# A change to a kernel

A Trainium2 kernel in raw Bass for eight cores. Each change is traced through the code before it is run; then its result is given, and at the end why.

## The inputs

From the reference program:

~~~python
kernel_name = 'mk_recurrent_d1_jaxref_2048_bf96e6'
def setup_inputs(seed: int = 0):
    np.random.seed(seed)
    _w = jnp.asarray
    def _L0_attn_setup():
        import jax, jax.numpy as jnp
        import numpy as np
        NUM_HEADS = 16
        ROPE_BASE = 10000.0
        def build_rope_cache(seq_len, n_elem):
            theta = 1.0 / ROPE_BASE ** (jnp.arange(0, n_elem, 2, dtype=jnp.float32) / n_elem)
            idx_theta = jnp.outer(jnp.arange(seq_len, dtype=jnp.float32), theta)
            return jnp.stack([jnp.cos(idx_theta), jnp.sin(idx_theta)], axis=-1)
        def apply_rope(x, rope):
            B, H, T, D = x.shape
            xt = x.transpose(0, 2, 1, 3)
            xs = xt.reshape(B, T, H, D // 2, 2)
            rc = rope[:T].reshape(1, T, 1, D // 2, 2)
            cos, sin = (rc[..., 0], rc[..., 1])
            x0, x1 = (xs[..., 0], xs[..., 1])
            out = jnp.stack([x0 * cos - x1 * sin, x1 * cos + x0 * sin], axis=-1)
            return out.reshape(B, T, H, D).transpose(0, 2, 1, 3)
        key = jax.random.key(seed)
        k1, k2, k3 = jax.random.split(key, 3)
        B, T, C = (2, 2048, 2048)
        x = jax.random.normal(k1, (B, T, C), dtype=jnp.float32)
        w_atten = jax.random.normal(k2, (3 * C, C), dtype=jnp.float32) * (1.0 / np.sqrt(C))
        w_proj = jax.random.normal(k3, (C, C), dtype=jnp.float32) * (1.0 / np.sqrt(C))
        return {'x': x, 'w_atten': w_atten, 'w_proj': w_proj}
    _L0_attn_in = _L0_attn_setup()
    def _L0_ffn_setup():
        import jax, jax.numpy as jnp
        import numpy as np
        def _sparsify_2to4(h):
            B, S, I = h.shape
            g = h.reshape(B, S, I // 4, 4)
            a = jnp.abs(g)
            _, idx = jax.lax.top_k(a, 2)
            pos = jnp.arange(4)
            mask = (pos == idx[..., 0:1]) | (pos == idx[..., 1:2])
            return (g * mask.astype(g.dtype)).reshape(B, S, I)
        key = jax.random.key(seed)
        k1, k2, k3, k4 = jax.random.split(key, 4)
        B, S, H, I = (4, 2048, 2048, 8192)
        x = jax.random.normal(k1, (B, S, H), dtype=jnp.float32)
        w_gate = jax.random.normal(k2, (H, I), dtype=jnp.float32) / np.sqrt(H)
        w_up = jax.random.normal(k3, (H, I), dtype=jnp.float32) / np.sqrt(H)
        w_down = jax.random.normal(k4, (I, H), dtype=jnp.float32) / np.sqrt(I)
        return {'x': x, 'w_gate': w_gate, 'w_up': w_up, 'w_down': w_down}
    _L0_ffn_in = _L0_ffn_setup()
    _d = {
        "L0_attn_x": _L0_attn_in["x"],
        "L0_attn_w_atten": _L0_attn_in["w_atten"],
        "L0_attn_w_proj": _L0_attn_in["w_proj"],
        "L0_ffn_w_gate": _L0_ffn_in["w_gate"],
        "L0_ffn_w_up": _L0_ffn_in["w_up"],
        "L0_ffn_w_down": _L0_ffn_in["w_down"],
    }
    _x0 = _d["L0_attn_x"]
    _d["L0_attn_x"] = jax.random.normal(jax.random.fold_in(jax.random.key(seed), 1), (4, 2048, 2048), dtype=_x0.dtype)
    del _x0
    return _d
~~~

## The kernel

This version passes the check below. Parts that the changes do not touch are left out, as marked.

~~~python
import numpy as np
import ml_dtypes
from contextlib import ExitStack
import concourse.bass as bass
import concourse.mybir as mybir
from concourse.bass_utils import run_bass_kernel_spmd
F32 = mybir.dt.float32
BF16 = mybir.dt.bfloat16
ALU = mybir.AluOpType
AF = mybir.ActivationFunctionType
B, T, C, H, D, I = 4, 2048, 2048, 16, 128, 8192
NF = C // 128
NG = H // 2
NGB = I // 512
NGU = 8 * NGB
NA = 6 * NG
NFP = 4
NPIECE = NA + 16 + NGU + 64
WIDE = 1152
EARLY = 128 + 8 * WIDE
SCALE = float(1.0 / np.sqrt(128.0))
LN_EPS = 1e-5
class Arena:
    def __init__(self, ap, cols):
        self.ap = ap
        self.cols = cols
        self.ptr = 0
        self.marks = []
    def alloc(self, f32cols, dtype=F32):
        f32cols = int(f32cols)
        a = self.ptr
        assert a + f32cols <= self.cols, f"arena overflow {a}+{f32cols}>{self.cols}"
        self.ptr = a + f32cols
        v = self.ap[:, a:a + f32cols]
        if dtype == BF16:
            v = v.bitcast(BF16)
        return v
    def mark(self):
        self.marks.append(self.ptr)
    def release(self):
        self.ptr = self.marks.pop()
SEMS = [
    "dFL", "dID", "dMK", "dRC", "dRS", "v_const",
    "dX0", "dX1", "dX2", "dX3", "v_bs", "v_ba", "a_ln", "a_rs", "v_mn", "a_bn", "v_nx", "a_nx", "p_xt", "a_xe",
    *[f"dA{i}" for i in range(7)], *[f"dB{i}" for i in range(8)],
    "p_u", "a_u", "dSW0", "dSW1", "a_sw", "dT0", "dT1", "dT2", "v_t1", "v_t2", "v_ro",
    "p_s", "v_mx", "v_nm", "a_ex", "v_rc", "v_nr", "p_pv", "a_y",
    "dYS", "dYL0", "dYL1", "p_pj", "dXI0", "dXI1", "dXI2", "dXI3", "v_c1", "v_c2",
    "p_gt", "p_up", "a_si", "v_h", "a_hb",
    "v_T", "v_gs", "p_w", "a_s1", "a_m5g", "a_s2", "a_g1", "a_g2", "v_c22", "v_c12", "v_h0", "v_h1",
    "v_sp", "v_fs", "dHB", "dHF", *[f"dF{i}" for i in range(12)],
    "v_ws", "p_m", "a_m5", "v_e", "v_y", "v_ue", "v_uc", "v_vy", "v_v12", "v_v21", "v_vd", "v_12", "v_21",
    "a_g", "dOUT",
]
NROUND = 32
ND = 3
LAST = 63
WS0 = 4 * (LAST + 1 - ND)
SETS = [(0, 1, 2, 6), (3, 4, 5, 7)]
BANK_OF = {1: 0, 2: 0, 6: 1, 3: 1, 7: 2, 4: 2, 5: 3}
SUM_OF = {5: 0, 6: 1, 7: 2, 3: 3}
PRODUCT_OF_GSUM = [5, 6, 7, 3]
NWS = 6
PRODUCTS = [("s", 0, 0, True), ("r", 1, 1, True), ("s", 1, 2, True), ("r", 0, 0, False),
            ("s", 2, 1, False), ("s", 3, 2, False), ("s", 4, 3, True)]
PRODUCT_OF_SUM = [0, 2, 4, 5, 6]
SUMS = [((0, 0), (0, 1), ALU.add), ((0, 0), (1, 1), ALU.add), ((1, 0), (1, 1), ALU.add),
        ((0, 1), (1, 1), ALU.subtract), ((1, 0), (0, 0), ALU.subtract)]
FORM_SUMS = [((1, 0), (0, 0), ALU.subtract), ((0, 0), (1, 1), ALU.add), ((0, 1), (1, 1), ALU.subtract),
             ((1, 0), (1, 1), ALU.add), ((0, 0), (0, 1), ALU.add)]
FORM_AT = [5, 0, 1, 2, 6, 3, 4]
PIECE_OF = {("k", 0): 0, ("q", 0): 1, ("k", 1): 4, ("q", 1): 5}
class Plan:
    def __init__(self, p):
# ... lines 75 to 77 left out
        self.nb = self.own // 128
        self.nw = H * self.nb
        self.nln = 16 if p else 9
        self.keys = 128 * self.nln
        self.nt = 2 if p else 3
        self.tw = self.own // self.nt
        self.qt = [(i * self.tw, self.tw) for i in range(self.nt)]
        self.kt = [(i * 384, 384) for i in range(3)] + ([(1152, 448), (1600, 448)] if p else [])
        self.vt = [list(range(2 * i, min(2 * i + 2, self.nln))) for i in range((self.nln + 1) // 2)]
        self.ahead = p == 0
        self.npe = 2 if self.ahead else 1
        self.npb = 3
        self.npt = 5 if self.ahead else 3
        self.pvlag = 4 if self.ahead else 3
        self.npv = 2
        self.order = [0, 1, 2, 4, 5, 6, 7, 3, 8] if self.ahead else list(range(self.nb))
        self.banks = [[0, 2, 0, 3, 2, 0, 2, 0, 0], [3, 0, 2, 0, 0, 2, 0, 2, 1]] if self.ahead else [[0] * self.nb] * 2
        self.lag = 2 if self.ahead else 1
        self.nraw = self.lag + 1
        self.nfill = 2 * self.nt
        self.nra = 6 if p else 7
        self.nrb = 8 if p else 6
        self.npair = ND * self.nt
        self.th = self.own // 2
        self.nh = 1 if p else 2
        self.sw = self.th // self.nh
# ... lines 104 to 152 left out
        self.rope_no = {u: r for r, u in enumerate(self.ropes)}
        self.last_unit = [max(u for u, un in enumerate(self.units[:self.nqkv]) if un[0] == n // 6 and
                              (n % 6 in (2, 3) if un[1] == "v" else PIECE_OF[un[1], un[2]] == n % 6))
                          for n in range(NA)]
# ... lines 157 to 161 left out
    def products(self):
        self.stream = []
        for R in range(ND, LAST + 1):
            if self.nh == 2:
                self.stream += [(R, k, j) for k in (1, 5, 6, 2, 7, 3, 4) for j in range(2)]
            else:
                self.stream += [(R, 1, 0)] if R == ND else []
                self.stream += [(R, k, 0) for k in (5, 6, 2, 7, 3)]
                self.stream += [(R + 1, 1, 0)] if R < LAST else []
                self.stream += [(R, 4, 0)]
        self.count = {x: n + 1 for n, x in enumerate(self.stream)}
    def sub(self, R, j):
        return (R - ND) * self.nh + j
    def spans(self, t):
        out, at = [], t * self.tw
        while at < (t + 1) * self.tw:
            end = min((t + 1) * self.tw, (at // self.th + 1) * self.th)
            out.append((at // self.th, at % self.th, (end - 1) % self.th + 1, at - t * self.tw))
            at = end
        return out
    def rows_done(self, gb):
        return self.npair + self.sub(4 * gb + 3, self.nh - 1) + 1
    def bank(self, r, slot):
        return 2 * slot + (r % 2 if self.nh == 1 else 0)
    def matmuls(self, u):
        g, kind, h2, t = self.units[u]
        if kind == "v":
            return 16 * len(self.vt[t]), 256
        if kind in ("gate", "up"):
            return 16, self.tw
        return 16, (self.kt if kind == "k" else self.qt)[t][1]
    def block(self, w):
        return self.order[w % self.nb]
    def blocks(self, w):
        return self.nln - self.nb + self.block(w) + 1
    def scores_at(self, w):
        return 512 * self.banks[w // self.nb % 2][self.block(w)]
    def windows(self):
        stream = [(u, mi, self.matmuls(u)[1]) for u in range(self.nstart, len(self.units))
                  for mi in range(self.matmuls(u)[0])]
        total = sum(s[2] for s in stream)
        want = [60 + self.blocks(w) if self.ahead else 27 + self.blocks(w) for w in range(self.nw)]
        if self.p:
            want = [x if w < self.nb * (H - 1) else 0.65 * x for w, x in enumerate(want)]
# ... lines 206 to 209 left out
        for w in range(self.nw + 1):
            two = []
            for share in ((0.5, 0.5) if self.ahead else (0.3, 0.7)):
                if w < self.nw:
                    due += share * want[w] / sum(want) * total
                part = []
                while pos < len(stream) and spent + stream[pos][2] / 2 <= due + 0.001:
                    u, mi, cols = stream[pos]
                    if part and part[-1][0] == u:
                        part[-1] = (u, part[-1][1], mi + 1)
                    else:
# ... lines 221 to 228 left out
            for u in ended[0] + ended[1]:
                slot_of[u] = w
        assert pos == len(stream)
        for w in range(self.nw):
            for u in self.needed(w):
                assert slot_of[u] <= w - 1 - self.lag, (self.p, w, u, slot_of[u])
            assert slot_of[self.value_unit(w)] <= w + self.pvlag - 1, (self.p, w)
    def needed(self, w):
        h, j = w // self.nb, self.block(w)
        end = 128 * self.blocks(w)
        out = [self.no[h // 2, "k", h % 2, t] for t, (c0, _) in enumerate(self.kt) if c0 < end]
        return out + [self.no[h // 2, "q", h % 2, t] for t, (c0, _) in enumerate(self.qt) if c0 < 128 * (j + 1)]
    def value_unit(self, w):
        return self.no[w // self.nb // 2, "v", 0, (self.blocks(w) - 1) // 2]
PLANS = [Plan(0), Plan(1)]
class Buffers:
    def __init__(self, A, P):
        KB = 256
        own, tw, th, w = P.own, P.tw, P.th, P.sw
        A.ptr = KB // 2
        XN = A.ptr
        self.xn_own = A.alloc(8 * own, BF16).rearrange("p (c x) -> p c x", x=own)
        YALL = A.ptr
        self.yav = A.alloc(8 * own, BF16).rearrange("p (c x) -> p c x", x=own)
        A.ptr = YALL
        x_at = [EARLY, EARLY + 8 * KB, EARLY + 16 * KB, YALL if P.p else EARLY + 24 * KB]
        self.x_nat = [A.ap[:, a:a + 8 * KB] for a in x_at]
        A.ptr = max(x_at) + 8 * KB
        RING = max(A.ptr, YALL + 8 * own)
        assert P.p == 0 or YALL + 8 * own + 2 * w <= RING
        A.ptr = RING
        self.ringA = [A.alloc(4 * KB, BF16) for _ in range(P.nra)]
        half, kw = P.keys // 2, max(x for _, x in P.kt)
        def three(n, cols):
            return [A.alloc(cols, BF16) for _ in range(n)]
        def values_of(cols):
            return A.alloc(cols, BF16).rearrange("p (j d) -> p j d", d=256)
        if P.p:
            self.rcos, self.rsin = three(2, half)
            self.kh, self.qh = three(3, half), three(3, own // 2)
            self.vg = [values_of(128 * P.nln) for _ in range(2)]
        else:
            self.kh, self.raw = three(3, half), three(P.nraw, kw // 2)
            self.mk, self.id = three(2, 64)
            vg1 = values_of(128 * P.nln)
            self.qh = three(3, own // 2)
            self.rcos, = three(1, half)
        PEXP = A.ptr
        self.pexp = [A.alloc(P.keys) for _ in range(P.npe)]
        self.pbf = three(P.npb, half)
        PT = A.ptr
        self.pT = [v.rearrange("p (k x) -> p k x", x=128) for v in three(P.npt, half)]
        if P.p:
            self.mk, self.id = three(2, 64)
            self.raw = three(P.nraw, kw // 2)
        else:
            self.vg = [values_of(128 * P.nln), vg1]
            self.rsin, = three(1, half)
        self.xsw = three(P.nraw, kw // 2)
        self.t1 = A.alloc(kw)
        self.t2 = A.alloc(kw)
        if P.p:
            self.xn_other = A.alloc(36 * KB, BF16).rearrange("p (c x) -> p c x", x=WIDE)
        ATT_END = A.ptr
        A.ptr = PEXP if P.p else PT
        self.xb = [A.alloc(4 * KB, BF16) for _ in range(2)]
        def by_half(v, rows):
            return [v[:, i * rows * th:(i + 1) * rows * th].rearrange("p (r x) -> p r x", x=th) for i in range(2)]
        A.ptr = YALL
        odd_q, odd_h = by_half(A.alloc(4 * own), 4), by_half(A.alloc(2 * own, BF16), 4)
        self.hs = by_half(A.alloc(2 * own, BF16), 4)
        A.ptr = RING
        self.ringB = [A.alloc(4 * KB, BF16) for _ in range(P.nrb)]
        HILO = A.ptr
# ... lines 303 to 306 left out
        QE = A.ptr
# ... lines 308 to 310 left out
        HBE = A.ptr
# ... lines 312 to 314 left out
        SG = A.ptr
# ... lines 316 to 320 left out
        H = A.ptr
# ... lines 322 to 326 left out
        FS = A.ptr
# ... lines 328 to 330 left out
        keep = [A.ap[:, FS + i * tw:FS + (i + 1) * tw] for i in range(2 * P.nfill)]
        assert FS + 2 * P.nfill * tw <= A.ptr and (P.p or ATT_END <= FS)
        self.graw = keep[0::2]
        self.uraw = keep[1::2]
        T1, T2, QE1 = T0 + 4 * th, T0 + 8 * th, QE + 4 * th
        if P.p:
            E = A.ptr
# ... lines 338 to 342 left out
        A.ptr = QE
        self.y_back = A.alloc(8 * own, BF16).rearrange("p (c x) -> p c x", x=own)
        A.ptr = T0 + 8 * th
        self.x_in = [A.alloc(own) for _ in range(4)]
        A.ptr = XN
        self.acc = [A.alloc(own) for _ in range(NF)]
        assert A.ptr <= RING
        self.e = A.ap[:, SG:SG + th]
        self.y = A.ap[:, SG + th:SG + 2 * th]
        self.m5 = m5[:, 0:th]
def build_nc():
    nc = bass.Bass("TRN2", target_bir_lowering=False)
    which = nc.dram_tensor("which", [1, 1], mybir.dt.int32, kind="ExternalInput").ap()
    xN = nc.dram_tensor("xN", [T, C], F32, kind="ExternalInput").ap()
    xT = nc.dram_tensor("xT", [C, WIDE], F32, kind="ExternalInput").ap()
    wqkv = nc.dram_tensor("wqkv", [NA, 128, 2048], F32, kind="ExternalInput").ap()
    wp = nc.dram_tensor("wp", [16, 128, 2048], F32, kind="ExternalInput").ap()
    wgu = nc.dram_tensor("wgu", [NGU, 128, 2048], F32, kind="ExternalInput").ap()
    wd = nc.dram_tensor("wd", [64, 128, 2048], F32, kind="ExternalInput").ap()
    ropeC = nc.dram_tensor("ropeC", [128, T], BF16, kind="ExternalInput").ap()
    ropeS = nc.dram_tensor("ropeS", [128, T], BF16, kind="ExternalInput").ap()
    ident = nc.dram_tensor("ident", [128, 128], BF16, kind="ExternalInput").ap()
    mask = nc.dram_tensor("mask", [128, 128], BF16, kind="ExternalInput").ap()
    out = nc.dram_tensor("out", [C, WIDE], F32, kind="ExternalOutput").ap()
    d_y = nc.dram_tensor("d_y", [128, 16 * WIDE], BF16).ap()
    d_F = nc.dram_tensor("d_F", [28 * 128, 4 * WIDE], BF16).ap()
    d_Fv = d_F.rearrange("(g f p) x -> p g f x", f=7, p=128)
    st = ExitStack()
    ARENA_COLS = 53120
    arena_t = st.enter_context(nc.sbuf_tensor("arena", [128, ARENA_COLS], F32))
    A = Arena(arena_t.ap(), ARENA_COLS)
# ... lines 374 to 382 left out
    rc = [A.alloc(1) for _ in range(2)]
    flag = A.alloc(1).bitcast(mybir.dt.int32)
    assert A.ptr <= 128
    BUFFERS = [Buffers(A, P) for P in PLANS]
    nc.const_aps.register(F32, LN_EPS, eps_c[:, 0:1])
    psum = st.enter_context(nc.psum_tensor("ps", [128, 8 * 512], F32)).ap()
    ps = [psum[:, i * 512:(i + 1) * 512] for i in range(8)]
    psX = [v[:].bitcast(BF16).rearrange("p (c x) -> p c x", x=128) for v in ps]
    psB = psum.rearrange("p (b x) -> p b x", x=512)
    S = {name: st.enter_context(nc.semaphore(name)) for name in SEMS}
    def wait_piece(e, P, n):
        if n < NA:
            e.wait_ge(S[f"dA{n % P.nra}"], 32 * (n // P.nra + 1))
        else:
            e.wait_ge(S[f"dB{(n - NA) % P.nrb}"], 16 * ((n - NA) // P.nrb + 1))
    def wait_bank(e, P, bank):
        if bank < 6:
            m = max(x for x in range(P.npair) if x % 3 == bank // 2) if P.p == 0 or bank >= 2 else -1
            if m >= P.nfill:
                e.wait_ge(S["v_h" if bank % 2 else "a_si"], m + 1)
            else:
                e.wait_ge(S["a_ex"], P.nw)
        else:
            e.wait_ge(S["a_y"], P.nw)
    def wait_piece_free(e, P, n):
        b = n - NA
        if b < 0:
            e.wait_ge(S["p_u"], P.last_unit[n] + 1)
        elif b < NFP:
            e.wait_ge(S["p_u"], P.nqkv + 2 * (P.nt * (b // 2) + P.nt - 1) + b % 2 + 1)
        elif b < 2 * ND:
            e.wait_ge(S["p_up" if b % 2 else "p_gt"], P.nt * (b // 2 + 1) - P.nfill)
        elif b < NGU:
            e.wait_ge(S["v_gs"], 4 * (b // 2 - ND) + (3 if b % 2 else 4))
            e.wait_ge(S["p_w"], P.count[b // 2, 4 if b % 2 else 2, P.nh - 1])
        elif b < NGU + 64:
            r = (b - NGU) // 2
            e.wait_ge(S["v_ws"], 5 * r + 5)
            e.wait_ge(S["p_m"], 7 * r + 4)
        else:
            e.wait_ge(S["p_pj"], P.nt * (b - NGU - 63))
    def prog_sync(e, P, M):
        def swap(r):
            u = P.ropes[r]
            cols = P.matmuls(u)[1]
            e.wait_ge(S["a_u"], u + 1)
            if r >= P.nraw:
                e.wait_ge(S["v_t2"], r - P.nraw + 1)
            b = r % P.nraw
            e.dma_start(out=M.xsw[b][0:64, 0:cols], in_=M.raw[b][64:128, 0:cols]).then_inc(S[f"dSW{b}"], 16)
            e.dma_start(out=M.xsw[b][64:128, 0:cols], in_=M.raw[b][0:64, 0:cols]).then_inc(S[f"dSW{b}"], 16)
# ... lines 434 to 443 left out
        def turn(w):
            n = P.blocks(w)
            e.wait_ge(S["v_nr"], w + 1)
            if w >= P.npt:
                e.wait_ge(S["p_pv"], w - P.npt + 1)
            e.dma_start_transpose(out=M.pT[w % P.npt][:, 0:n, :],
                                  in_=M.pbf[w % 3][:, 0:128 * n]).then_inc(S[f"dT{w % 3}"], 16)
        for w in range(P.nw):
            if not P.ahead:
                for u in P.early[w] + P.late[w]:
                    if u in P.rope_no:
# ... lines 455 to 458 left out
        def load_form(n):
            g, k, b = n // 7, n % 7, P.form_slot[n]
            before = P.form_before[n]
            if before is not None:
                e.wait_ge(S["p_m"], 7 * (8 * (before // 7) + 7) + before % 7 + 1)
            e.dma_start(out=M.form[b].rearrange("p c x -> p (c x)"),
                        in_=d_Fv[:, g, FORM_AT[k], 0:8 * P.th]).then_inc(S[f"dF{b}"], 16)
        def store_plain(gb):
            g, c0, c1 = gb // 4, gb % 4 * 2 * P.th, (gb % 4 + 1) * 2 * P.th
            e.wait_ge(S["v_sp"], 16 * (gb + 1))
            e.dma_start(out=d_Fv[:, g, 5, c0:c1].rearrange("p (c x) -> p c x", x=P.th),
                        in_=M.hs[1][:, 2:4, :]).then_inc(S["dHB"], 16)
            e.dma_start(out=d_Fv[:, g, 6, c0:c1].rearrange("p (c x) -> p c x", x=P.th),
                        in_=M.hs[0][:, 0:2, :]).then_inc(S["dHB"], 16)
        def store_sums(gb):
            g, c0, c1 = gb // 4, gb % 4 * 2 * P.th, (gb % 4 + 1) * 2 * P.th
            e.wait_ge(S["v_fs"], 5 * (gb + 1))
            e.dma_start(out=d_Fv[:, g, 0:5, c0:c1],
                        in_=M.fs.rearrange("p f c x -> p f (c x)")).then_inc(S["dHF"], 16)
# ... lines 478 to 513 left out
        def load_x(f):
            e.dma_start(out=M.x_in[f % 4][:], in_=xT[f * 128:(f + 1) * 128, 0:P.own]).then_inc(S[f"dXI{f % 4}"], 16)
        for half in range(2):
            e.wait_ge(S["p_m"], P.y_after[half])
            e.dma_start(out=M.y_back[:, 8 * half:8 * half + 8, :].rearrange("p c x -> p (c x)"),
                        in_=d_y[:, 8 * half * P.own:8 * (half + 1) * P.own]).then_inc(S[f"dYL{half}"], 16)
        for f in range(4):
            e.wait_ge(S["p_m"], P.x_after[f])
# ... lines 522 to 529 left out
    def prog_tensor(e, P, M):
        def xn(tok, cols, f):
            if tok >= P.tok0:
                return M.xn_own[:, f, tok - P.tok0:tok - P.tok0 + cols]
            return M.xn_other[:, f, tok:tok + cols]
        def steps(part):
            for u, m0, m1 in part:
# ... lines 537 to 549 left out
                elif kind == "v":
                    if m0 == 0:
                        wait_piece(e, P, 6 * g + 2)
                        wait_piece(e, P, 6 * g + 3)
                    wv = [M.ringA[(6 * g + 2 + i) % P.nra][:].rearrange("p (c d) -> p c d", d=256) for i in range(2)]
                    for mi in range(m0, m1):
                        tc, f = P.vt[t][mi // NF], mi % NF
                        if g == 0 and f == 0:
                            e.wait_ge(S["a_xe"], 2 * (tc + 1))
                        mm = e.matmul(bank[:, (mi // NF) * 256:(mi // NF + 1) * 256], xn(tc * 128, 128, f),
                                      wv[f // 8][:, f % 8, :], start=(f == 0), stop=(f == NF - 1))
                else:
# ... lines 562 to 564 left out
                    if m0 == 0:
                        wait_piece(e, P, n)
                        if g == 0:
                            e.wait_ge(S["a_xe"], 2 * ((tok + cols + 127) // 128))
                    w = M.ringA[n % P.nra][:].rearrange("p (c d) -> p c d", d=128)
                    for f in range(m0, m1):
                        mm = e.matmul(bank[:, 0:cols], w[:, f, :], xn(tok, cols, f),
# ... lines 572 to 574 left out
        def turn_x(i):
            e.wait_ge(S["a_nx" if i % 2 else "v_nx"], i // 2 + 1)
            for b in range(2):
                if i >= 2:
                    e.wait_ge(S["a_xe"], 2 * (i - 2) + b + 1)
                for c in range(8):
                    mm = e.transpose(psX[2 * (i % 2) + b][:, c, :],
                                     M.xb[i % 2][:, (8 * b + c) * 128:(8 * b + c + 1) * 128], M.id[:])
                mm.then_inc(S["p_xt"])
        def scores(w):
# ... lines 585 to 589 left out
            if w == 0:
                e.wait_ge(S["a_xe"], 2 * P.nln)
            elif not P.ahead:
                e.wait_ge(S["a_ex"], w)
            elif w >= 2:
# ... lines 595 to 600 left out
            mm.then_inc(S["p_s"])
        def values(w):
            h, n = w // P.nb, P.blocks(w)
            e.wait_ge(S[f"dT{w % 3}"], 16 * (w // 3 + 1))
            if w >= P.npv:
                e.wait_ge(S["a_y"], w - P.npv + 1)
            e.wait_ge(S["a_u"], P.value_unit(w) + 1)
            v = M.vg[(h // 2) % 2]
            for k in range(n):
                mm = e.matmul(ps[7 - w % P.npv][:, 0:128], v[:, k, (h % 2) * 128:(h % 2 + 1) * 128], M.pT[w % P.npt][:, k, :],
                              start=(k == 0), stop=(k == n - 1))
            mm.then_inc(S["p_pv"])
# ... lines 613 to 621 left out
        for w in range(P.nw):
            scores(w)
            if P.ahead:
                steps(P.parts[w][0])
                if w >= P.pvlag:
                    values(w - P.pvlag)
            else:
                if w >= P.pvlag:
                    values(w - P.pvlag)
                steps(P.parts[w][0])
            steps(P.parts[w][1])
        def gate_up(m, up):
            b = 2 * (m % 3) + up
            n = NA + 2 * (m // P.nt) + up
            wait_piece(e, P, n)
            if b < 4:
                e.wait_ge(S["a_ex"], P.nw)
            else:
                e.wait_ge(S["a_u"], len(P.units))
            w = M.ringB[(n - NA) % P.nrb][:].rearrange("p (c d) -> p c d", d=128)
            for f in range(NF):
                mm = e.matmul(ps[b][:, 0:P.tw], w[:, f, :], M.xn_own[:, f, m % P.nt * P.tw:(m % P.nt + 1) * P.tw],
                              start=(f == 0), stop=(f == NF - 1))
            mm.then_inc(S["p_up" if up else "p_gt"])
        m = P.nfill
        if P.ahead:
            values(P.nw - 4)
            values(P.nw - 3)
            gate_up(m, 0)
            values(P.nw - 2)
            gate_up(m, 1)
            gate_up(m + 1, 0)
            values(P.nw - 1)
            gate_up(m + 1, 1)
        else:
            values(P.nw - 3)
            gate_up(m, 0)
            values(P.nw - 2)
            gate_up(m, 1)
            gate_up(m + 1, 0)
            values(P.nw - 1)
            gate_up(m + 1, 1)
        for m in range(P.nfill + 2, P.npair):
            gate_up(m, 0)
            gate_up(m, 1)
        def gate_up_product(R, k, j):
            i = P.sub(R, j)
# ... lines 669 to 716 left out
            for c in range(8):
                mm = e.matmul(ps[bank][:, 0:P.sw], w[:, c, :], x[:, c, :],
                              start=(k in (1, 5) and c == 0), stop=(c == 7), skip_group_check=k not in (1, 5))
            mm.then_inc(S["p_w"])
        for R, k, j in P.stream:
            gate_up_product(R, k, j)
        def product(r, k):
# ... lines 724 to 734 left out
            w = w.rearrange("p (c d) -> p c d", d=128)
            before = r - (1 if P.nh == 2 else 2)
            if not first:
                e.wait_ge(S[("a_m5", "v_e", "v_y")[slot]], r + 1)
            elif before >= 0:
                e.wait_ge(S[("v_12", "v_21", "v_uc", "v_vd")[slot]], before + 1)
            elif k == 0:
                e.wait_ge(S["a_g1"], P.nsub)
# ... lines 743 to 747 left out
            for j in range(P.nh):
                for c in range(8):
                    mm = e.matmul(psB[:, b + j, 0:P.sw], w[:, c, :],
                                  M.form[P.form_slot[n]][:, c, j * P.sw:(j + 1) * P.sw],
                                  start=(first and c == 0), stop=(c == 7), skip_group_check=not first)
            mm.then_inc(S["p_m"])
        for r in range(NROUND):
# ... lines 755 to 771 left out
    def prog_scalar(e, P, M):
        def leave(u):
# ... lines 774 to 785 left out
            else:
# ... lines 787 to 794 left out
                e.copy(M.raw[b][:, 0:cols], bank[:, 0:cols]).then_inc(S["a_u"])
                if P.ahead:
                    e.wait_ge(S["a_u"], u + 1)
                    if r >= P.nraw:
# ... lines 799 to 801 left out
                elif u < P.nstart:
# ... lines 803 to 806 left out
                    e.dma_start(out=M.xsw[b][64:128, 0:cols], in_=M.raw[b][0:64, 0:cols]).then_inc(S[f"dSW{b}"], 16)
        def leave_y(w):
            h, j = w // P.nb, P.block(w)
            e.wait_ge(S["p_pv"], w + 1)
            e.copy(M.yav[:, h, j * 128:(j + 1) * 128], ps[7 - w % P.npv][:, 0:128]).then_inc(S["a_y"])
# ... lines 812 to 826 left out
        for i in range(P.nln):
            e.wait_ge(S["v_ba"], i + 1)
            if i >= 2 and i % 2 == 0:
                e.wait_ge(S["v_nx"], i // 2)
            elif i >= 2:
# ... lines 832 to 851 left out
        for w in range(P.nw):
# ... lines 853 to 860 left out
            e.activation(M.pexp[w % P.npe][:, 0:n], psum[:, P.scores_at(w):P.scores_at(w) + n], AF.Exp,
                         bias=nm[w % 2][:], scale=SCALE, accum_out=den[w % 2][:]).then_inc(S["a_ex"])
            if w >= P.pvlag:
                leave_y(w - P.pvlag)
            for u in P.late[w]:
                leave(u)
        def activate(m):
            if m < P.nfill:
                e.wait_ge(S["a_u"], P.nqkv + 2 * m + 1)
                src = M.graw[m]
            else:
                e.wait_ge(S["p_gt"], m + 1 - P.nfill)
                src = ps[2 * (m % 3)][:, 0:P.tw]
            if m >= 2:
                e.wait_ge(S["v_h"], m - 1)
            e.activation(M.sgd[m % 2][:], src, AF.Silu).then_inc(S["a_si"])
        def square_pair(m):
            r, t = m // P.nt, m % P.nt
            e.wait_ge(S["v_h"], m + 1)
            spans = P.spans(t)
            for half, x0, x1, at in spans:
                e.activation(M.q[0][half][:, r, x0:x1], M.hd[m % 2][:, at:at + x1 - x0], AF.Square)
            for half, x0, x1, at in spans[:-1]:
                e.copy(M.hbf[0][half][:, r, x0:x1], M.hd[m % 2][:, at:at + x1 - x0])
            half, x0, x1, at = spans[-1]
            e.copy(M.hbf[0][half][:, r, x0:x1], M.hd[m % 2][:, at:at + x1 - x0]).then_inc(S["a_hb"])
        if P.ahead:
            leave_y(P.nw - 4)
            leave_y(P.nw - 3)
            activate(0)
            activate(1)
            square_pair(0)
            leave_y(P.nw - 2)
            activate(2)
            square_pair(1)
            activate(3)
            square_pair(2)
            leave_y(P.nw - 1)
        else:
            for w in range(P.nw - P.pvlag, P.nw - 1):
                leave_y(w)
            activate(0)
            activate(1)
            leave_y(P.nw - 1)
            square_pair(0)
        m = 4 if P.ahead else 2
        square_pair(m - 1)
        for m in range(m, P.npair):
            activate(m)
            if m > (4 if P.ahead else 2):
                square_pair(m - 1)
        square_pair(P.npair - 1)
        def seed_b(R, j):
            i = P.sub(R, j)
            a, b, _, _ = SETS[i % 2]
            e.wait_ge(S["p_w"], P.count[R, 1, j])
            if i >= 2:
                e.wait_ge(S["v_c12"], i - 1)
            else:
                wait_bank(e, P, b)
            e.copy(ps[b][:, 0:P.sw], ps[a][:, 0:P.sw]).then_inc(S["a_s1"])
        def keep_m5(R, j):
            i = P.sub(R, j)
            e.wait_ge(S["p_w"], P.count[R, 5, j])
            if i >= 2:
                e.wait_ge(S["v_c12"], i - 1)
            else:
                e.wait_ge(S["v_h"], P.npair)
            e.copy(M.m5g[i % 2], ps[SETS[i % 2][3]][:, 0:P.sw]).then_inc(S["a_m5g"])
        def seed_c(R, j):
            i = P.sub(R, j)
            _, b, c, _ = SETS[i % 2]
            e.wait_ge(S["p_w"], P.count[R, 6, j])
            if i >= 2:
                e.wait_ge(S["v_h0"], i - 1)
            else:
                wait_bank(e, P, c)
            e.copy(ps[c][:, 0:P.sw], ps[b][:, 0:P.sw]).then_inc(S["a_s2"])
        def silu_near(R, j):
            i = P.sub(R, j)
            e.wait_ge(S["p_w"], P.count[R, 2, j])
            if i >= 2:
                e.wait_ge(S["v_h0"], i - 1)
            e.activation(M.sg[i % 2][0], ps[SETS[i % 2][0]][:, 0:P.sw], AF.Silu).then_inc(S["a_g1"])
        def silu_far(R, j):
            i = P.sub(R, j)
            e.wait_ge(S["v_c12"], i + 1)
            if i >= 2:
                e.wait_ge(S["v_h1"], i - 1)
            e.activation(M.sg[i % 2][1], M.c12[i % 2], AF.Silu).then_inc(S["a_g2"])
        def square(R, j):
            i, gb = P.sub(R, j), R // 4
            own = slice(j * P.sw, (j + 1) * P.sw)
            e.wait_ge(S["v_h1"], i + 1)
            if gb == 1:
                e.wait_ge(S["dYS"], 16)
            if gb >= 2:
                e.wait_ge(S["v_sp"], 16 * (gb - 1))
            for half in range(2):
                e.activation(M.q[gb % 2][half][:, R % 4, own], M.h[i % 2][:, half, :], AF.Square)
            e.copy(M.hbf[gb % 2][0][:, R % 4, own], M.h[i % 2][:, 0, :])
            e.copy(M.hbf[gb % 2][1][:, R % 4, own], M.h[i % 2][:, 1, :]).then_inc(S["a_hb"])
# ... lines 963 to 988 left out
        def silu_rows(r):
            k = 2 * (r - 24)
            e.wait_ge(S["v_uc"], r + 1)
            e.wait_ge(S["v_v12"], r - 23)
            e.activation(M.acc[k][:], M.acc[k][:], AF.Silu).then_inc(S["a_g"])
            e.wait_ge(S["v_v21"], r - 23)
            e.wait_ge(S["v_vd"], r + 1)
            e.activation(M.acc[k + 1][:], M.acc[k + 1][:], AF.Silu).then_inc(S["a_g"])
# ... lines 997 to 1007 left out
    def prog_vector(e, P, M):
# ... lines 1009 to 1032 left out
        def normalise(i):
            e.wait_ge(S["v_ba"], i + 1)
            e.wait_ge(S["a_rs"], i + 1)
            if i >= 2:
                e.wait_ge(S["p_xt"], 2 * (i - 2) + 2)
            e.tensor_scalar(M.xb[i % 2][:], M.x_nat[i % 4][:], bmv[i % 2][:, 0:1], rs[i % 2][:, 0:1],
                            ALU.subtract, ALU.mult).then_inc(S["v_nx"])
# ... lines 1040 to 1070 left out
        def largest(w):
            b = w % 2
            e.wait_ge(S["p_s"], w + 1)
            if w >= 2:
                e.wait_ge(S["v_nm"], w - 1)
            e.tensor_reduce(mx[b][:], psum[:, P.scores_at(w):P.scores_at(w) + 128 * P.blocks(w)],
                            mybir.AxisListType.X, ALU.max).then_inc(S["v_mx"])
            e.wait_ge(S["v_mx"], w + 1)
            if w >= 2:
                e.wait_ge(S["a_ex"], w - 1)
            e.tensor_scalar_mul(nm[b][:], mx[b][:], -SCALE).then_inc(S["v_nm"])
        def divide(w):
            b, n = w % 2, 128 * P.blocks(w)
            e.wait_ge(S["a_ex"], w + 1)
            if w >= 2:
                e.wait_ge(S["v_nr"], w - 1)
            e.reciprocal(rc[b][:], den[b][:]).then_inc(S["v_rc"])
            e.wait_ge(S["v_rc"], w + 1)
            if w >= 3:
                e.wait_ge(S[f"dT{w % 3}"], 16 * (w // 3))
            e.tensor_scalar_mul(M.pbf[w % P.npb][:, 0:n], M.pexp[w % P.npe][:, 0:n],
                                rc[b][:, 0:1]).then_inc(S["v_nr"])
        for w in range(P.nw + 1):
# ... lines 1094 to 1103 left out
            if w >= P.lag:
                for u in P.early[w - P.lag] + P.late[w - P.lag]:
                    if u in P.rope_no:
                        rope(P.rope_no[u])
        def thin(gb, half, step):
            c = 16 * gb + 8 * half
            q, hi, lo = M.q[gb % 2][half], M.hi, M.lo
# ... lines 1111 to 1131 left out
            else:
# ... lines 1133 to 1136 left out
                else:
                    e.wait_ge(S["dYS"], 16)
                e.tensor_tensor(M.hs[half], M.hbf[gb % 2][half], M.mkv, ALU.mult).then_inc(S["v_sp"])
        def form_sums(gb, which=range(5)):
            quarter = [[M.hs[t][:, 2 * i:2 * i + 2, :] for t in range(2)] for i in range(2)]
            e.wait_ge(S["v_sp"], 16 * (gb + 1))
            if gb:
                e.wait_ge(S["dHF"], 16 * gb)
            for f in which:
                (i0, t0), (i1, t1), op = FORM_SUMS[f]
                e.tensor_tensor(M.fs[:, f], quarter[i0][t0], quarter[i1][t1], op).then_inc(S["v_fs"])
# ... lines 1148 to 1163 left out
        def thin_then(gb, r):
            if r == 0:
                thin(gb, 0, 1)
            elif r == 1:
                thin(gb, 0, 5)
                thin(gb, 0, 6)
            elif r == 2:
                thin(gb, 1, 1)
                thin(gb, 1, 2)
            else:
                thin(gb, 1, 7)
                thin(gb, 1, 8)
        def x_form(i):
            near0, far0 = M.xn_own[:, 0:8, 0:P.th], M.xn_own[:, 0:8, P.th:2 * P.th]
            near1, far1 = M.xn_own[:, 8:16, 0:P.th], M.xn_own[:, 8:16, P.th:2 * P.th]
            if i:
                e.wait_ge(S["v_T"], i)
            if i == 0 and P.ahead:
                for k in range(3):
                    e.wait_ge(S[f"dT{k}"], 16 * (P.nw // 3))
            elif i == 1 and P.ahead:
                e.wait_ge(S["p_pv"], P.nw - 3)
            elif i < 3:
                e.wait_ge(S["p_pv"], P.nw)
            if i == 0:
                e.tensor_tensor(M.tf[0], far0, near0, ALU.subtract).then_inc(S["v_T"])
            elif i == 1:
                e.tensor_tensor(M.tf[1], far1, M.tf[0], ALU.subtract).then_inc(S["v_T"])
            elif i == 2:
                e.tensor_tensor(M.tf[2], near1, M.tf[1], ALU.subtract).then_inc(S["v_T"])
            else:
                e.wait_ge(S["p_up"], P.npair - P.nfill)
                e.tensor_tensor(far0, far1, far0, ALU.subtract).then_inc(S["v_T"])
        def gate_sum(R, i):
            s = 4 * (R - ND) + i
            if i == 0:
                wait_piece(e, P, NA + 2 * R)
                wait_piece(e, P, NA + 2 * R + 1)
            if s >= NWS:
                R0, i0 = ND + (s - NWS) // 4, (s - NWS) % 4
                e.wait_ge(S["p_w"], P.count[R0, PRODUCT_OF_GSUM[i0], P.nh - 1])
            gate, up = M.ringB[2 * R % P.nrb], M.ringB[(2 * R + 1) % P.nrb]
            a11, a12 = gate[:, 0:1024], gate[:, 1024:2048]
            a21, a22 = up[:, 0:1024], up[:, 1024:2048]
            to = M.ws[s % NWS][:]
            if i == 0:
                e.tensor_tensor(to, a21, a22, ALU.add).then_inc(S["v_gs"])
            elif i == 1:
                e.wait_ge(S["v_gs"], s)
                e.tensor_tensor(to, M.ws[(s - 1) % NWS][:], a11, ALU.subtract).then_inc(S["v_gs"])
            elif i == 2:
                e.tensor_tensor(to, a11, a21, ALU.subtract).then_inc(S["v_gs"])
            else:
                e.wait_ge(S["v_gs"], s - 1)
                e.tensor_tensor(to, a12, M.ws[(s - 2) % NWS][:], ALU.subtract).then_inc(S["v_gs"])
        def up_far(R, j):
            i = P.sub(R, j)
            e.wait_ge(S["p_w"], P.count[R, 7, j])
            e.wait_ge(S["a_m5g"], i + 1)
            if i >= 2:
                e.wait_ge(S["v_h1"], i - 1)
            e.tensor_tensor(M.c22[i % 2], ps[SETS[i % 2][2]][:, 0:P.sw], M.m5g[i % 2], ALU.add).then_inc(S["v_c22"])
        def gate_far(R, j):
            i = P.sub(R, j)
            e.wait_ge(S["p_w"], P.count[R, 3, j])
            if i >= 2:
                e.wait_ge(S["a_g2"], i - 1)
            e.tensor_tensor(M.c12[i % 2], ps[SETS[i % 2][1]][:, 0:P.sw], M.m5g[i % 2], ALU.add).then_inc(S["v_c12"])
        def multiply(R, j):
            i = P.sub(R, j)
            e.wait_ge(S["p_w"], P.count[R, 4, j])
            e.wait_ge(S["a_g1"], i + 1)
            e.wait_ge(S["a_hb"], P.npair + i - 1)
            e.tensor_tensor(M.h[i % 2][:, 0, :], M.sg[i % 2][0], ps[SETS[i % 2][2]][:, 0:P.sw],
                            ALU.mult).then_inc(S["v_h0"])
            e.wait_ge(S["a_g2"], i + 1)
            e.wait_ge(S["v_c22"], i + 1)
            e.tensor_tensor(M.h[i % 2][:, 1, :], M.sg[i % 2][1], M.c22[i % 2], ALU.mult).then_inc(S["v_h1"])
        def weight_sum(r, i):
# ... lines 1243 to 1252 left out
            else:
                before = WS0 + s - NWS
                e.wait_ge(S["p_w"], P.count[ND + before // 4, PRODUCT_OF_GSUM[before % 4], P.nh - 1])
            w = [M.ringB[(pc[j] - NA) % P.nrb][:, 1024 * h:1024 * h + 1024] for j, h in enumerate((i0, i1))]
            e.tensor_tensor(M.ws[(WS0 + s) % NWS][:], w[0], w[1], op).then_inc(S["v_ws"])
        def halves(v):
            return v.rearrange("p (j x) -> p j x", x=P.sw)
# ... lines 1260 to 1325 left out
                e.tensor_tensor(o22, bd, y_, ALU.add).then_inc(S["v_vd"])
        for m in range(P.npair):
            e.wait_ge(S["a_si"], m + 1)
            if m < P.nfill:
                e.wait_ge(S["a_u"], P.nqkv + 2 * m + 2)
                up = M.uraw[m]
            else:
                e.wait_ge(S["p_up"], m + 1 - P.nfill)
                up = ps[2 * (m % 3) + 1][:, 0:P.tw]
            if m >= 2:
                e.wait_ge(S["a_hb"], m - 1)
            e.tensor_tensor(M.hd[m % 2][:], M.sgd[m % 2][:], up, ALU.mult).then_inc(S["v_h"])
            if m == (1 if P.ahead else 0):
                x_form(0)
            elif m == (3 if P.ahead else 1):
                gate_sum(ND, 0)
                gate_sum(ND, 1)
            elif m == 2:
                x_form(1)
            elif m == (4 if P.ahead else 3):
                gate_sum(ND, 2)
                gate_sum(ND, 3)
            elif m == (5 if P.ahead else 4):
                x_form(2)
        x_form(3)
        for R in range(ND, LAST + 1):
            if R > ND:
                for j in range(P.nh):
                    multiply(R - 1, j)
            if R < LAST:
                gate_sum(R + 1, 0)
                gate_sum(R + 1, 1)
# ... lines 1358 to 1396 left out
            e.wait_ge(S[f"dXI{f % 4}"], 16 * (f // 4 + 1))
            e.tensor_tensor(tile, tile, M.x_in[f % 4][:, t * P.tw:(t + 1) * P.tw], ALU.add).then_inc(S["v_c2"])
        e.wait_ge(S["dOUT"], 16 * NF * P.nt)
    def prog_gpsimd(e, P, M):
        for n in range(NPIECE):
            if n in P.behind:
                e.wait_ge(S[f"dX{P.behind[n] % 4}"], 16 * (P.behind[n] // 4 + 1))
            if n < NA:
                if n >= P.nra:
                    wait_piece_free(e, P, n - P.nra)
                p = P.first[n] if n < 6 else n
                b = p % P.nra
                if n >= P.nra:
                    wait_piece(e, P, n - 1)
                e.dma_start(out=M.ringA[b][:, 0:1024], in_=wqkv[p][:, 0:1024]).then_inc(S[f"dA{b}"], 16)
                if n >= P.nra:
                    e.wait_ge(S[f"dA{b}"], 32 * (n // P.nra) + 16)
                e.dma_start(out=M.ringA[b][:, 1024:2048], in_=wqkv[p][:, 1024:2048]).then_inc(S[f"dA{b}"], 16)
            else:
                b = n - NA
                if b >= P.nrb:
                    wait_piece_free(e, P, n - P.nrb)
                elif b >= P.nra:
                    e.wait_ge(S["v_ro"], len(P.ropes))
                else:
                    wait_piece_free(e, P, max(x for x in range(NA) if x % P.nra == b))
                if b < NGU:
                    src = wgu[b]
                elif b < NGU + 64:
                    src = wd[b - NGU]
                else:
                    src = wp[b - NGU - 64]
                e.dma_start(out=M.ringB[b % P.nrb][:], in_=src).then_inc(S[f"dB{b % P.nrb}"], 16)
    def by_core(e, prog):
        e.wait_ge(S["dFL"], 16)
        f = e.alloc_register("which_" + prog.__name__)
        e.reg_load(f, flag[0:1, 0:1])
        with e.If_eq(f, 0):
            prog(e, PLANS[0], BUFFERS[0])
        with e.Else():
            prog(e, PLANS[1], BUFFERS[1])
    def run_sync(e):
        e.dma_start(out=flag[0:1, 0:1], in_=which[:]).then_inc(S["dFL"], 16)
        for i in range(3):
            e.dma_start(out=BUFFERS[0].x_nat[i][:], in_=xN[i * 128:(i + 1) * 128, :]).then_inc(S[f"dX{i}"], 16)
        by_core(e, prog_sync)
    def run_tensor(e):
        by_core(e, prog_tensor)
    def run_scalar(e):
        by_core(e, prog_scalar)
    def run_vector(e):
        by_core(e, prog_vector)
    def run_gpsimd(e):
        by_core(e, prog_gpsimd)
# ... lines 1451 to 1458 left out
def _host_stage(x_full, w_atten, w_proj, w_gate, w_up, w_down):
# ... lines 1460 to 1462 left out
    wv = w_atten[2 * C:3 * C].reshape(NG, 256, 2, 8, 128).transpose(0, 2, 4, 3, 1).reshape(NG, 2, 128, 2048)
    wqkv = np.ascontiguousarray(np.stack(
        [wk[0::2], wq[0::2], wv[:, 0], wv[:, 1], wk[1::2], wq[1::2]], axis=1)).reshape(NA, 128, 2048)
    wpp = np.ascontiguousarray(w_proj.reshape(16, 128, NF, 128).transpose(0, 3, 2, 1)).reshape(16, 128, 2048)
# ... lines 1467 to 1478 left out
    for core in range(8):
# ... lines 1480 to 1483 left out
        in_maps.append({
            "which": np.full((1, 1), p, dtype=np.int32),
            "xN": np.ascontiguousarray(x_full[b]), "xT": xTc,
            "wqkv": wqkv, "wp": wpp,
            "wgu": wgu, "wd": wdp,
            "ropeC": rope_c, "ropeS": rope_s,
# ... lines 1490 to 1511 left out
~~~

## The check

Each version is built for the chip and then run in the instruction-level simulator with its race detector on. The run must end, and the outputs must be finite and agree with the reference within bounds. A version can fail by a data race, a semaphore race, a deadlock, NaN or inf, wrong values, a read of memory that it has not written, or a refusal by the build. The simulator fills memory that was never written with NaN and refuses most reads of bytes that still belong to an earlier tile.

## Change 1, to the kernel above

~~~diff
--- before.py
+++ after.py
@@ -42,7 +42,7 @@
 SEMS = [
     "dFL", "dID", "dMK", "dRC", "dRS", "v_const",
     "dX0", "dX1", "dX2", "dX3", "v_bs", "v_ba", "a_ln", "a_rs", "v_mn", "a_bn", "v_nx", "a_nx", "p_xt", "a_xe",
-    *[f"dA{i}" for i in range(7)], *[f"dB{i}" for i in range(8)],
+    *[f"dA{i}" for i in range(7)], *[f"dC{i}" for i in range(7)], *[f"dB{i}" for i in range(8)],
     "p_u", "a_u", "dSW0", "dSW1", "a_sw", "dT0", "dT1", "dT2", "v_t1", "v_t2", "v_ro",
     "p_s", "v_mx", "v_nm", "a_ex", "v_rc", "v_nr", "p_pv", "a_y",
     "dYS", "dYL0", "dYL1", "p_pj", "dXI0", "dXI1", "dXI2", "dXI3", "v_c1", "v_c2",
@@ -87,8 +87,8 @@
         self.ahead = p == 0
         self.npe = 2 if self.ahead else 1
         self.npb = 3
-        self.npt = 5 if self.ahead else 3
-        self.pvlag = 4 if self.ahead else 3
+        self.npt = 6 if self.ahead else 3
+        self.pvlag = 5 if self.ahead else 3
         self.npv = 2
         self.order = [0, 1, 2, 4, 5, 6, 7, 3, 8] if self.ahead else list(range(self.nb))
         self.banks = [[0, 2, 0, 3, 2, 0, 2, 0, 0], [3, 0, 2, 0, 0, 2, 0, 2, 1]] if self.ahead else [[0] * self.nb] * 2
@@ -277,7 +277,7 @@
         self.pexp = [A.alloc(P.keys) for _ in range(P.npe)]
         self.pbf = three(P.npb, half)
         PT = A.ptr
-        self.pT = [v.rearrange("p (k x) -> p k x", x=128) for v in three(P.npt, half)]
+        turned = three(P.npt if P.p else 5, half)
         if P.p:
             self.mk, self.id = three(2, 64)
             self.raw = three(P.nraw, kw // 2)
@@ -287,6 +287,12 @@
         self.xsw = three(P.nraw, kw // 2)
         self.t1 = A.alloc(kw)
         self.t2 = A.alloc(kw)
+        if P.p == 0:
+            TAIL = A.ptr
+            A.ptr = 44672
+            assert TAIL <= A.ptr
+            turned += three(1, half)
+        self.pT = [v.rearrange("p (k x) -> p k x", x=128) for v in turned]
         if P.p:
             self.xn_other = A.alloc(36 * KB, BF16).rearrange("p (c x) -> p c x", x=WIDE)
         ATT_END = A.ptr
@@ -392,7 +398,8 @@
     S = {name: st.enter_context(nc.semaphore(name)) for name in SEMS}
     def wait_piece(e, P, n):
         if n < NA:
-            e.wait_ge(S[f"dA{n % P.nra}"], 32 * (n // P.nra + 1))
+            e.wait_ge(S[f"dA{n % P.nra}"], 16 * (n // P.nra + 1))
+            e.wait_ge(S[f"dC{n % P.nra}"], 16 * (n // P.nra + 1))
         else:
             e.wait_ge(S[f"dB{(n - NA) % P.nrb}"], 16 * ((n - NA) // P.nrb + 1))
     def wait_bank(e, P, bank):
@@ -645,14 +652,14 @@
             mm.then_inc(S["p_up" if up else "p_gt"])
         m = P.nfill
         if P.ahead:
-            values(P.nw - 4)
-            values(P.nw - 3)
+            for w in range(P.nw - P.pvlag, P.nw - 2):
+                values(w)
             gate_up(m, 0)
+            gate_up(m, 1)
             values(P.nw - 2)
-            gate_up(m, 1)
             gate_up(m + 1, 0)
+            gate_up(m + 1, 1)
             values(P.nw - 1)
-            gate_up(m + 1, 1)
         else:
             values(P.nw - 3)
             gate_up(m, 0)
@@ -885,16 +892,18 @@
             half, x0, x1, at = spans[-1]
             e.copy(M.hbf[0][half][:, r, x0:x1], M.hd[m % 2][:, at:at + x1 - x0]).then_inc(S["a_hb"])
         if P.ahead:
-            leave_y(P.nw - 4)
-            leave_y(P.nw - 3)
+            for w in range(P.nw - P.pvlag, P.nw - 2):
+                leave_y(w)
             activate(0)
             activate(1)
             square_pair(0)
-            leave_y(P.nw - 2)
             activate(2)
             square_pair(1)
+            leave_y(P.nw - 2)
             activate(3)
             square_pair(2)
+            activate(4)
+            square_pair(3)
             leave_y(P.nw - 1)
         else:
             for w in range(P.nw - P.pvlag, P.nw - 1):
@@ -903,11 +912,11 @@
             activate(1)
             leave_y(P.nw - 1)
             square_pair(0)
-        m = 4 if P.ahead else 2
+        m = 5 if P.ahead else 2
         square_pair(m - 1)
         for m in range(m, P.npair):
             activate(m)
-            if m > (4 if P.ahead else 2):
+            if m > (5 if P.ahead else 2):
                 square_pair(m - 1)
         square_pair(P.npair - 1)
         def seed_b(R, j):
@@ -1335,14 +1344,14 @@
             if m >= 2:
                 e.wait_ge(S["a_hb"], m - 1)
             e.tensor_tensor(M.hd[m % 2][:], M.sgd[m % 2][:], up, ALU.mult).then_inc(S["v_h"])
-            if m == (1 if P.ahead else 0):
+            if m == (2 if P.ahead else 0):
                 x_form(0)
-            elif m == (3 if P.ahead else 1):
+            elif m == (4 if P.ahead else 1):
                 gate_sum(ND, 0)
                 gate_sum(ND, 1)
-            elif m == 2:
+            elif m == (3 if P.ahead else 2):
                 x_form(1)
-            elif m == (4 if P.ahead else 3):
+            elif m == (6 if P.ahead else 3):
                 gate_sum(ND, 2)
                 gate_sum(ND, 3)
             elif m == (5 if P.ahead else 4):
@@ -1407,11 +1416,17 @@
                 p = P.first[n] if n < 6 else n
                 b = p % P.nra
                 if n >= P.nra:
-                    wait_piece(e, P, n - 1)
+                    before = (n - 1) % P.nra, 16 * ((n - 1) // P.nra + 1)
+                    e.wait_ge(S[f"dA{before[0]}"], before[1])
+                    if P.p:
+                        e.wait_ge(S[f"dC{before[0]}"], before[1])
                 e.dma_start(out=M.ringA[b][:, 0:1024], in_=wqkv[p][:, 0:1024]).then_inc(S[f"dA{b}"], 16)
                 if n >= P.nra:
-                    e.wait_ge(S[f"dA{b}"], 32 * (n // P.nra) + 16)
-                e.dma_start(out=M.ringA[b][:, 1024:2048], in_=wqkv[p][:, 1024:2048]).then_inc(S[f"dA{b}"], 16)
+                    if P.p:
+                        e.wait_ge(S[f"dA{b}"], 16 * (n // P.nra + 1))
+                    else:
+                        e.wait_ge(S[f"dC{before[0]}"], before[1])
+                e.dma_start(out=M.ringA[b][:, 1024:2048], in_=wqkv[p][:, 1024:2048]).then_inc(S[f"dC{b}"], 16)
             else:
                 b = n - NA
                 if b >= P.nrb:
~~~

### Trace

1. Hunks in order.
- SEMS: seven names dC0..dC6.
- Plan: core kind 0 gets npt 5→6 and pvlag 4→5.
- Buffers: `turned`; a sixth pT of 576 columns at 44672 for kind 0; ATT_END moves.
- wait_piece: dA and dC at 16 each, instead of dA at 32.
- Tensor tail: values 139..143 and gate_up(6), gate_up(7) reordered.
- Scalar tail: leave_y, activate and square_pair reordered, and the main loop starts at m=5.
- Vector: x_form and gate_sum trips move.
- gpsimd: waits between ring halves change, and the second half counts on dC.

2. Semaphore names. The list holds 113 names before and 120 after, under the 256 hardware semaphores on the core, of which some are reserved. This closes.

3. Ring A counts. Piece n adds 16 to `dA{b}` for columns 0:1024 and 16 to `dC{b}` for 1024:2048. Kind 0, n=7: before=(6,16); dA6≥16, first half into slot 0, dC6≥16, second half. n=20: before=(5,48), slot 6. n=47: before=(4,112), slot 5, and readers wait for 112 on both names. Since 16·(47//7+1)=112, the totals agree. Kind 1 with nra=6, n=47: before=(4,128), own `dA5`≥128, and wait_piece also asks 128. Counts close.

4. Can two DMAs in flight share a dA or dC? The Trainium skill warns that early engine increments of a second DMA can fill the count of a first, and that a queue does not order completions. Piece n+nra adds to the same names as n. Its issue follows `wait_piece_free(e, P, n - P.nra)`, a p_u wait on a matmul, and tensor reached that matmul only after wait_piece saw both names in full. So piece 0 has landed before piece 7 adds to dA0 or dC0. Both halves of a slot now have separate names, which removes sharing inside a piece. The first pieces take slots through `P.first`, set in left-out lines, but both halves use the same b. No semaphore race follows.

5. Space and aliasing of the sixth pT. Kind 0: xn_own ends at 9344, RING=18560, ringA ends at 25728, kh 27456, raw 28032, mk/id 28160, vg1 29312, qh 31040, rcos 31616, pexp 33920, pbf 35648, five pT 38528, vg0 39680, rsin 40256, xsw 40832, t1/t2 41600. TAIL=41600 is below 44672, and ATT_END=45248. The arena has 53120. `ATT_END <= FS` guards graw and uraw, which are written while attention runs. FS and the buffers below it are set in left-out lines of Buffers, so neither that assert nor the neighbours at 44672..45248 can be formed. This stays open as a risk.

6. The transpose into the sixth slot. The view is bf16 [128, 9, 128] like the other five, and byte offset 178688 is a multiple of 32. It is produced by dma_start_transpose, `pT[w % 6]`. turn(5) needs no p_pv, and turn(6) waits p_pv≥1, so slot 0 has been read. turn(143) waits p_pv≥138, which covers values(137), the former user of slot 5. values(143) reads n blocks and turn(143) writes the same n. No unwritten block is read.

7. The dT names are three for six slots. Is a wait of values(w) met by increments of turn(w+3)? divide(w+3) waits `dT{w % 3}` ≥16·((w+3)//3), that is, turn(w) complete, before it gives v_nr=w+4, for which turn(w+3) waits. Increments of w+3 therefore start after w is full. pbf reuse uses the same wait. Closed.

8. Steady lag of five. In window w tensor runs values(w-5), which waits a_y≥w-6; that is leave_y(w-7), issued by scalar in window w-2. Window 5 runs values(0), and window 143 runs values(138). The asserted bound on value units loosens to w+4. leave(u) for values, which overwrites vg, is partly left out, as is windows; whether its p_pv wait comes early enough cannot be read there.

9. Tail order on tensor and scalar. Tensor: values 139, 140, 141, gate_up(6,0), (6,1), values(142), gate_up(7,0), (7,1), values(143). values(142) needs a_y≥141 and values(143) needs a_y≥142; scalar does leave_y 139..141 first, so 142 is available before any activate. The gate_up banks 0..3 need only `a_ex`≥144, and values use banks 7 and 6. values(143) uses bank 6, which leave_y(141) has emptied. No cycle is found in this pair.

10. Tail on scalar and vector. activate(2) needs v_h≥1, square_pair(1) v_h≥2, activate(3) v_h≥2, square_pair(2) v_h≥3, activate(4) v_h≥3, square_pair(3) v_h≥4. Vector at m=3 needs a_si≥4 and a_hb≥2, both earlier in scalar order. x_form(0) at m=2 waits all dT; turn(143) asks only p_pv≥138, so it arrives. x_form(1) at m=3 waits p_pv≥141, met by values(140). At m=4, a_hb≥3 comes from square_pair(2). m=5 needs activate(5), after leave_y(143), which needs values(143). Nothing in values(143) waits on vector's m=5. The scalar loop: square_pair(4), activate(5), activate(6), square_pair(5), ..., final square_pair(8). Each pair occurs once and in order, so v_h and a_hb counts hold.

11. New early write: square_pair(3) writes row 1 of q[0] and hbf[0] before leave_y(143). By then p_pv≥143 is known, so only values(143) is live, reading pT[5] and vg[1], since (15//2)%2=1. vg1 lies at 28160..29312. Before, only row 0 was written this early. QE is set in left-out lines. If hi plus lo take 2304 columns, QE is 27008, row 1 of half 0 ends at exactly 28160 and half 1 starts at 29312: vg1 would fill just rows 2 and 3. That is arithmetic under an assumption; the placement fits but is not proven.

12. x_form targets. tf[1] is written with values 141..143 outstanding, now slots 3, 4, 5, at 37376..38528 and 44672..45248; formerly slots 1..3 starting at 36224. tf[0] waits only for dT, so in the passing code it ends before the live pT slots; tf[1] is contiguous after it. A tf[1] ending by 36224 avoids all new live slots. x_form(2) still waits p_pv≥144, and gate_sum(ND,2..3) now comes after it on the same queue. gate_sum(ND,0..1) at m=4 keeps its place after x_form(1); its ws address is left out, and values(143) reading slot 5 may still be running then.

13. Weighing. Counts, order and reuse close on printed lines. The riskiest new access is the transpose into columns 44672..45248, live until values(143), beside later-phase buffers with unseen addresses. `ATT_END <= FS` protects the kept gate and up rows, and p_pv≥144 in x_form(2) orders vector work after m=5. Should one overlap without order, a data race would come first. The forecast is a pass.

Verdict before the run: it passes the check (chance of passing: 82 in 100).

### Result

The version passed the check. It also gave the right result on a Trainium2 chip.

## Why change 1 passed

A near version failed with a semaphore race:

~~~text
SemaphoreRace: Pool (I-55653) waits for semaphore $126 dA6 >= 16, which can be met by Pool (I-55650) (incremented it to 16) and also by Pool (I-55651) (incremented it to 32): on hardware the wait may pass after either.
~~~

From that version to this one:

~~~diff
--- before.py
+++ after.py
@@ -43,5 +43,5 @@
     "dFL", "dID", "dMK", "dRC", "dRS", "v_const",
     "dX0", "dX1", "dX2", "dX3", "v_bs", "v_ba", "a_ln", "a_rs", "v_mn", "a_bn", "v_nx", "a_nx", "p_xt", "a_xe",
-    *[f"dA{i}" for i in range(7)], *[f"dB{i}" for i in range(8)],
+    *[f"dA{i}" for i in range(7)], *[f"dC{i}" for i in range(7)], *[f"dB{i}" for i in range(8)],
     "p_u", "a_u", "dSW0", "dSW1", "a_sw", "dT0", "dT1", "dT2", "v_t1", "v_t2", "v_ro",
     "p_s", "v_mx", "v_nm", "a_ex", "v_rc", "v_nr", "p_pv", "a_y",
@@ -399,5 +399,6 @@
     def wait_piece(e, P, n):
         if n < NA:
-            e.wait_ge(S[f"dA{n % P.nra}"], 32 * (n // P.nra + 1))
+            e.wait_ge(S[f"dA{n % P.nra}"], 16 * (n // P.nra + 1))
+            e.wait_ge(S[f"dC{n % P.nra}"], 16 * (n // P.nra + 1))
         else:
             e.wait_ge(S[f"dB{(n - NA) % P.nrb}"], 16 * ((n - NA) // P.nrb + 1))
@@ -1415,14 +1416,16 @@
                 p = P.first[n] if n < 6 else n
                 b = p % P.nra
-                if n >= P.nra and P.p:
-                    wait_piece(e, P, n - 1)
-                elif n >= P.nra:
-                    e.wait_ge(S[f"dA{(n - 1) % P.nra}"], 32 * ((n - 1) // P.nra) + 16)
+                if n >= P.nra:
+                    before = (n - 1) % P.nra, 16 * ((n - 1) // P.nra + 1)
+                    e.wait_ge(S[f"dA{before[0]}"], before[1])
+                    if P.p:
+                        e.wait_ge(S[f"dC{before[0]}"], before[1])
                 e.dma_start(out=M.ringA[b][:, 0:1024], in_=wqkv[p][:, 0:1024]).then_inc(S[f"dA{b}"], 16)
-                if n >= P.nra and P.p:
-                    e.wait_ge(S[f"dA{b}"], 32 * (n // P.nra) + 16)
-                elif n >= P.nra:
-                    wait_piece(e, P, n - 1)
-                e.dma_start(out=M.ringA[b][:, 1024:2048], in_=wqkv[p][:, 1024:2048]).then_inc(S[f"dA{b}"], 16)
+                if n >= P.nra:
+                    if P.p:
+                        e.wait_ge(S[f"dA{b}"], 16 * (n // P.nra + 1))
+                    else:
+                        e.wait_ge(S[f"dC{before[0]}"], before[1])
+                e.dma_start(out=M.ringA[b][:, 1024:2048], in_=wqkv[p][:, 1024:2048]).then_inc(S[f"dC{b}"], 16)
             else:
                 b = n - NA
~~~

The place most easily broken is the Pool ring on `which` 0, where both halves of piece n-1 may be in flight when the first half of piece n is held back. In the near version that wait read `32 * ((n - 1) // P.nra) + 16` on a name that both halves raise. At n=7 this is `dA6 >= 16`, while piece 6 issued both halves without a wait between them. The message names this wait and two increments, to 16 and to 32. The first two increments of `dA6` are the two halves of piece 6, the first load into slot 6.

The deciding rule is the message's: a wait must not be open to an increment that it did not count, that can help to meet it in place of those it counted, and that is ordered neither after the wait nor after them. The Trainium skill supports it: a DMA's 16 arrives as separate engine increments, so two DMAs in flight on one semaphore can fill a count together.

The passing lines count the second half on `dC{b}`. `dA6 >= 16` can then be met by the first half alone, and `wait_piece` asks 16 per trip of both names. Piece n+7 cannot add early, since `wait_piece_free` waits for `p_u` from a matmul that followed both waits. In the kernel before the change, Pool waited with `wait_piece(e, P, n - 1)` for the full 32, and for `32 * (n // P.nra) + 16` before issuing the second half.

The trace in hindsight. The forecast was right. Step 4 decided it: "separate names, which removes sharing inside a piece". Step 2 is false: "113 names before and 120 after" recounts to 112 and 119, still under the 256 on the core, of which some are reserved. Step 12 is false in "with values 141..143 outstanding": at m=3 vector holds `a_si` ≥ 4, `activate(3)` follows `leave_y(142)`, and that waits `p_pv` ≥ 143, so only values(143) can remain, in slot 5; formerly likewise slot 3 alone, not "slots 1..3". Steps 5, 11 and 12 rested on left-out addresses, and step 12's "contiguous after it" is a guess. The pass shows that the simulator reported no race there; the correct chip result is one further run.

To carry over. When a wait for half of a two-DMA load is loosened so that both halves may be in flight, check that each half raises its own semaphore and that every reader's waits cover the halves it reads.
